# Top-two mixture of experts, gated causal attention, second mixture of experts

A Trainium2 kernel in raw Bass, and a series of changes to it. Each change is traced through the code, then its result is given.

The kernel runs a mixture-of-experts layer, an attention layer and a second mixture-of-experts layer over activations held in SBUF in `x_all`. In a mixture layer the tensor engine multiplies each 128-row tile by eight experts into two PSUM banks, `y_low` and `y_high`, alternating between two pairs of banks. The vector engine chains the gated `y_low` experts through `lower`, the scalar engine scales the `y_high` experts into `scaled`, GPSIMD sums those into `upper`, and `finish` adds both into `x_all`. Steps handle groups of four tiles in a software pipeline, with gating for the next group and normalisation for the one after it running alongside. Each engine has its own queue, and counted semaphores order the handovers and, with queue order, the buffer reuse.

## The inputs

The reference program's inputs, by name, type and shape:

~~~text
L0_attn_x: float32 [16, 256, 128]
L0_attn_Wq: float32 [128, 128]
L0_attn_Wk: float32 [128, 128]
L0_attn_Wv: float32 [128, 128]
L0_attn_Wo: float32 [128, 128]
L0_attn_Wf: float32 [128, 16]
L0_ffn_Wg: float32 [128, 8]
L0_ffn_We: float32 [8, 128, 128]
L0_ffn_be: float32 [8, 128]
~~~

## The kernel

This version passes the check below. Parts that the changes do not touch are left out, as marked.

~~~python
import concourse.bass as bass
from concourse import mybir
from contextlib import ExitStack
FP32 = mybir.dt.float32
FP32R = mybir.dt.float32r
BF16 = mybir.dt.bfloat16
U32 = mybir.dt.uint32
ALU = mybir.AluOpType
ACT = mybir.ActivationFunctionType
AX = mybir.AxisListType
P = 128
EPS = 1e-5
BANK = 512
def at_least(eng, sem, value):
    if isinstance(value, int) and value <= 0:
        return
    eng.wait_ge(sem, value)
def wait_apart(eng, sem, value, counted):
    eng.wait_ge(sem, value)
    eng.sem_inc(counted, 1)
def run_steps(eng, step, first, last, body, unroll, after=None):
    lo, hi = body
    for i in range(first, lo):
        step(i, i)
        if after is not None:
            after(i)
    with eng.Fori(0, (hi - lo) // unroll) as k:
        for part in range(unroll):
            step(k * unroll + (lo + part), lo + part)
    for i in range(hi, last):
        step(i, i)
def run_layers(eng, moe1, attention, moe2, groups, seqs, after=None):
    def moe_steps(part, first, last, after=None):
        run_steps(eng, lambda i, s: [part(i, s, k) for k in range(4)], first, last, (2, groups - 2), 2, after)
    def beside(i_attention, moe, i_moe):
        for k in range(6):
            attention(i_attention, i_attention, k)
            if k < 4:
                moe(i_moe, i_moe, k)
# ... lines 40 to 47 left out
def constants(nc, ctx, w, c):
    sem = lambda name: ctx.enter_context(nc.semaphore(name))
    experts_in, small_in, bias_in = sem("experts_in"), sem("small_in"), sem("bias_in")
    filled, zeroed, split_hi, bias_hi = sem("filled"), sem("bias_zeroed"), sem("split_hi"), sem("bias_hi")
    pool_made, weights_split = sem("pool_made"), sem("weights_split")
    E, D = c["E"], P
    def load_weights(sp):
        sp.dma_start(c["we"][:, :, :], w["We"].rearrange("e h d -> h e d")).then_inc(experts_in, 16)
        sp.dma_start(c["wg"][:, :], w["Wg"]).then_inc(experts_in, 16)
    def load_rest(sp):
        sp.wait_ge(zeroed, 1)
        for part in range(3):
            for q in range(4):
                row = 32 * part + q * E
                sp.dma_start(c["bias"][row:row + E, q * D:(q + 1) * D], w["be"]).then_inc(bias_in, 16)
        for name in ("Wq", "Wk", "Wv", "Wo", "Wf"):
            sp.dma_start(c[name][:, :], w[name]).then_inc(small_in, 16)
    def make(pool):
        nc.gpsimd.memset(c["minus_half"][:, :], -0.5).then_inc(pool_made, 1)
        nc.gpsimd.memset(c["ident"][:, :], 0.0).then_inc(filled, 1)
        nc.gpsimd.memset(c["bias"][:, :], 0.0).then_inc(zeroed, 1)
        pool.wait_ge(filled, 1)
        nc.gpsimd.affine_select(out=c["ident"][:, :], in_=c["ident"][:, :], compare_op=ALU.not_equal, fill=1.0,
                                base=0, pattern=[[-1, P]], channel_multiplier=1).then_inc(filled, 1)
        nc.gpsimd.iota(c["expert_no"][:, :], pattern=[[1, E]], base=0, channel_multiplier=0,
                       allow_small_or_imprecise_dtypes=True).then_inc(pool_made, 1)
        pool.wait_ge(pool_made, 2)
    def split_high(act):
        nc.scalar.preload_act_table_set("natural_log_exp_and_others")
        act.wait_ge(experts_in, 16 * 2)
        nc.scalar.activation(c["we_hi"][:, :], c["we"][:, :, :].rearrange("p e d -> p (e d)"), ACT.Copy).then_inc(split_hi, 1)
        nc.scalar.activation(c["wg_hi"][:, :], c["wg"][:, :], ACT.Copy).then_inc(split_hi, 1)
    def split_low(dve):
        dve.wait_ge(split_hi, 2)
        nc.vector.tensor_tensor(c["wg_lo"][:, :], c["wg"][:, :], c["wg_hi"][:, :].bitcast(FP32), ALU.subtract)
        nc.vector.tensor_tensor(c["we_lo"][:, :], c["we"][:, :, :].rearrange("p e d -> p (e d)"),
                                c["we_hi"][:, :].bitcast(FP32), ALU.subtract).then_inc(weights_split, 1)
        dve.wait_ge(pool_made, 2)
    def split_bias(dve):
        dve.wait_ge(bias_in, 16 * 12)
        nc.vector.tensor_copy(c["bias_split"][:, :], c["bias"][:, :]).then_inc(bias_hi, 1)
        dve.wait_ge(bias_hi, 1)
        nc.vector.tensor_tensor(c["bias_split"][64:96, :], c["bias"][64:96, :],
                                c["bias_split"][64:96, :].bitcast(FP32), ALU.subtract).then_inc(bias_hi, 1)
    return dict(load_weights=load_weights, load_rest=load_rest, make=make, split_high=split_high,
                           split_low=split_low, split_bias=split_bias, filled=filled, small_in=small_in,
                           weights_split=weights_split, bias_hi=bias_hi)
def moe_tiles(nc, ctx, E, Q, D):
    sb = lambda name, shape, dt: ctx.enter_context(nc.sbuf_tensor("m_" + name, shape, dt))
# ... lines 97 to 99 left out
    rstd = sb("rstd", [P, 2, Q], FP32)
    neg_mean = sb("neg_mean", [P, 2, Q], FP32)
    shift = sb("shift", [P, 2, Q], FP32)
    xn = sb("xn", [P, Q, D], FP32)
    xt_hi = sb("xt_hi", [P, 2, Q * P], FP32R)
    xt_lo = sb("xt_lo", [P, 2, Q * P], FP32R)
    best = sb("best", [P, Q, 8], FP32)
    best_no = sb("best_no", [P, Q, 8], U32)
    gap = sb("gap", [P, Q], FP32)
    egap = sb("egap", [P, Q], FP32)
    denom = sb("denom", [P, Q], FP32)
    g1 = sb("g1", [P, Q], FP32)
    g2 = sb("g2", [P, Q], FP32)
    hot1 = sb("hot1", [P, Q, E], FP32)
    hot2 = sb("hot2", [P, Q, E], FP32)
    gates = sb("gates", [P, 2, Q, E], FP32)
    gates3 = sb("gates3", [P, 3, Q * E], FP32R)
    gates_t = sb("gates_t", [3 * Q * E, P], FP32R)
    scaled = sb("scaled", [P, 2, 4, D], FP32)
    pair = sb("pair", [P, 2, 2, D], FP32)
    upper = sb("upper", [P, 2, D], FP32)
    lower = sb("lower", [P, 2, 4, D], FP32)
    return (stats, moments, var_eps, rstd, neg_mean, shift, xn, xt_hi, xt_lo,
            best, best_no, gap, egap, denom, g1, g2, hot1, hot2,
            gates, gates3, gates_t, scaled, pair, upper, lower)
def moe_layer(nc, ctx, c, made, tiles, banks, x_all, tag, x_dram=None, out_dram=None, before=None):
    E, Q, G = c["E"], 4, x_all.shape[1] // 4
    D = P
    sem = lambda name: ctx.enter_context(nc.semaphore(tag + name))
    (stats, moments, var_eps, rstd, neg_mean, shift, xn, xt_hi, xt_lo,
     best, best_no, gap, egap, denom, g1, g2, hot1, hot2,
     gates, gates3, gates_t, scaled, pair, upper, lower) = tiles
    y_low = [banks[0], banks[2]]
    y_high = [banks[1], banks[3]]
    gate_bank = banks[4]
    gates_t_view = gate_bank[0:3 * Q * E, P:2 * P]
    xt_bank = bias_bank = banks[5]
    logits = gate_bank[:, 0:Q * E].rearrange("p (q e) -> p q e", e=E)
    x_in = sem("x_in")
    stat_done, mom_done, eps_done = sem("stat_done"), sem("mom_done"), sem("eps_done")
    rstd_done, shift_done, xn_done = sem("rstd_done"), sem("shift_done"), sem("xn_done")
    xt_ready, hi_ready, lo_ready = sem("xt_ready"), sem("hi_ready"), sem("lo_ready")
    logits_ready, chain = sem("logits_ready"), sem("gate_chain")
    no_ready, egap_ready = sem("no_ready"), sem("egap_ready")
    gates_ready, gates_t_ready, gates_t_copied = sem("gates_ready"), sem("gates_t_ready"), sem("gates_t_copied")
    bias_ready, bias_added = sem("bias_ready"), sem("bias_added")
    y_ready, high_used = sem("y_ready"), sem("high_used")
    low_chain, pair_done, upper_done, upper_used = sem("low_chain"), sem("pair_done"), sem("upper_done"), sem("upper_used")
    stored, waited = sem("stored"), sem("waited")
    CH = 8
    def load_group(sp, g):
        at_least(sp, x_in, g * 16)
        sp.dma_start(x_all[:, bass.ds(g * Q, Q), :],
                     x_dram[bass.ds(g * (Q * P), Q * P), :].rearrange("(q p) d -> p q d", p=P)).then_inc(x_in, 16)
    def store(sp):
        with sp.Fori(0, G) as g:
            sp.wait_ge(upper_used, g * Q + Q)
            sp.dma_start(out_dram[bass.ds(g * (Q * P), Q * P), :].rearrange("(q p) d -> p q d", p=P),
                         x_all[:, bass.ds(g * Q, Q), :]).then_inc(stored, 16)
        sp.wait_ge(stored, 16 * G)
    def gpsimd(pool):
        def add_upper(i, q):
            t = i * Q + q
            pool.wait_ge(high_used, t + 1)
            nc.gpsimd.tensor_tensor(pair[:, q % 2], scaled[:, q % 2, 0:2], scaled[:, q % 2, 2:4],
                                    ALU.add).then_inc(pair_done, 1)
            pool.wait_ge(pair_done, t + 1)
            at_least(pool, upper_used, t - 1)
            nc.gpsimd.tensor_tensor(upper[:, q % 2], pair[:, q % 2, 0], pair[:, q % 2, 1],
                                    ALU.add).then_inc(upper_done, 1)
        def part(i, s, q):
            N, B, b, n = s + 2 < G, 0 <= s, s % 2, i + 3
            if B:
                add_upper(i, q)
            if q == 0 and N:
                pool.wait_ge(eps_done, n)
                nc.gpsimd.tensor_tensor(rstd[:, b], var_eps[:, b], c["minus_half"][:, 0:Q],
                                        ALU.pow).then_inc(rstd_done, 1)
                pool.wait_ge(rstd_done, n)
                nc.gpsimd.tensor_tensor(shift[:, b], neg_mean[:, b], rstd[:, b], ALU.mult).then_inc(shift_done, 1)
        return part
    def scalar(act):
        def experts(i, s, q):
            t = i * Q + q
            act.wait_ge(y_ready, t + 1)
            at_least(act, pair_done, t - 1)
            for j in range(4):
                last = nc.scalar.activation(scaled[:, q % 2, j], y_high[q % 2][:, j * D:(j + 1) * D], ACT.Copy,
                                            scale=gates[:, s % 2, q, 4 + j:5 + j])
            last.then_inc(high_used, 1)
        def part(i, s, q):
            b, n = s % 2, i + 3
            N, A, B = s + 2 < G, -1 <= s and s + 1 < G, 0 <= s
            if q == 0 and B:
                act.wait_ge(gates_t_ready, i + 1)
                nc.scalar.activation(gates_t[:, :], gates_t_view, ACT.Copy).then_inc(gates_t_copied, 1)
            if q == 3 and N:
                act.wait_ge(xt_ready, n)
                nc.scalar.activation(xt_hi[:, b], xt_bank[:, :], ACT.Copy).then_inc(hi_ready, 1)
            if B:
                experts(i, s, q)
            if q == 1 and A:
                act.wait_ge(chain, (i + 1) * CH + 2)
                nc.scalar.activation(egap[:, :], gap[:, :], ACT.Exp).then_inc(egap_ready, 1)
            if q == 1 and N:
                act.wait_ge(shift_done, n)
                for k in range(Q):
                    last = nc.scalar.activation(xn[:, k], x_all[:, bass.ds((i + 2) * Q + k, 1), :].rearrange("p a d -> p (a d)"),
                                                ACT.Identity, scale=rstd[:, b, k:k + 1], bias=shift[:, b, k:k + 1])
                last.then_inc(xn_done, 1)
        return part
    def vector(dve):
        tile = lambda t: x_all[:, bass.ds(t, 1), :].rearrange("p a d -> p (a d)")
        every = c["expert_no"][:, :].unsqueeze(1).broadcast_to([P, Q, E])
        def expert(i, s, q, j):
            t = i * Q + q
            if j == 0:
                dve.wait_ge(y_ready, t + 1)
            else:
                dve.wait_ge(low_chain, t * 4 + j)
            nc.vector.scalar_tensor_tensor(out=lower[:, q % 2, j], in0=y_low[q % 2][:, j * D:(j + 1) * D],
                                           scalar=gates[:, s % 2, q, j:j + 1],
                                           in1=tile(t) if j == 0 else lower[:, q % 2, j - 1],
                                           op0=ALU.mult, op1=ALU.add).then_inc(low_chain, 1)
        def finish(t, q):
            dve.wait_ge(upper_done, t + 1)
            dve.wait_ge(low_chain, t * 4 + 4)
            nc.vector.tensor_tensor(tile(t), lower[:, q % 2, 3], upper[:, q % 2], ALU.add).then_inc(upper_used, 1)
        def link(n, k, ins):
            ins.then_inc(chain, 1)
        def after_link(n, k):
            dve.wait_ge(chain, (n - 1) * CH + k)
        def part(i, s, q):
            N, A, B = s + 2 < G, -1 <= s and s + 1 < G, 0 <= s
            a, b, m, n = (s + 1) % 2, s % 2, i + 3, i + 2
            flat = gates[:, a].rearrange("p q e -> p (q e)")
            if q == 0 and B:
                dve.wait_ge(bias_ready, i + 1)
                xg = x_all[:, bass.ds(i * Q, Q), :].rearrange("p q d -> p (q d)")
                nc.vector.tensor_tensor(xg, xg, bias_bank[:, :], ALU.add).then_inc(bias_added, 1)
            if q == 0 and N:
                if x_dram is not None:
                    dve.wait_ge(x_in, m * 16)
                else:
                    dve.wait_ge(before["x_done"], 2 * m)
                for k in range(Q):
                    last = nc.vector.bn_stats(stats[:, k], tile((i + 2) * Q + k))
                last.then_inc(stat_done, 1)
            if B:
                if q == 0:
                    dve.wait_ge(bias_added, i + 1)
                expert(i, s, q, 0)
            if q == 0 and N:
                wait_apart(dve, stat_done, m, waited)
# ... lines 254 to 261 left out
            if q == 2 and A:
# ... lines 263 to 265 left out
                dve.wait_ge(egap_ready, n)
                link(n, 3, nc.vector.tensor_scalar(denom[:, :], egap[:, :], 2.0, 2.0, ALU.mult, ALU.add))
            if q == 3 and A:
                after_link(n, 6)
                link(n, 7, nc.vector.tensor_tensor(gates[:, a], hot1[:, :, :], hot2[:, :, :], ALU.add))
            if B:
                expert(i, s, q, 1)
            if q == 0 and N:
                dve.wait_ge(mom_done, m)
                nc.vector.tensor_scalar(neg_mean[:, b], moments[:, b, :, 0], -1.0, None, ALU.mult)
                nc.vector.tensor_scalar(var_eps[:, b], moments[:, b, :, 1], EPS, None, ALU.add).then_inc(eps_done, 1)
            if q == 1 and A:
                after_link(n, 1)
# ... lines 279 to 285 left out
            if q == 3 and A:
                after_link(n, 7)
                nc.vector.tensor_copy(gates3[:, 0], flat)
                link(n, 8, nc.vector.tensor_copy(gates3[:, 2], flat))
            if B:
                expert(i, s, q, 2)
            if q == 3 and A:
                after_link(n, 8)
                nc.vector.tensor_tensor(gates3[:, 1], flat, gates3[:, 0].bitcast(FP32), ALU.subtract).then_inc(gates_ready, 1)
            if q == 3 and N:
                dve.wait_ge(hi_ready, m)
                nc.vector.tensor_tensor(xt_lo[:, b], xt_bank[:, :], xt_hi[:, b].bitcast(FP32), ALU.subtract).then_inc(lo_ready, 1)
            if B and not (s == 0 and q == 0):
                finish(i * Q + q - 1, (q - 1) % 2)
            if q == 2 and A:
                after_link(n, 4)
                nc.vector.tensor_tensor(hot1[:, :, :], hot1[:, :, :], g1[:, :].unsqueeze(2).broadcast_to([P, Q, E]), ALU.mult)
                link(n, 5, nc.vector.tensor_tensor(g2[:, :], egap[:, :], g1[:, :], ALU.mult))
            if B:
                expert(i, s, q, 3)
            if q == 2 and A:
                after_link(n, 5)
                link(n, 6, nc.vector.tensor_tensor(hot2[:, :, :], hot2[:, :, :], g2[:, :].unsqueeze(2).broadcast_to([P, Q, E]),
                                                   ALU.mult))
            if q == 3 and s == G - 1:
                finish(G * Q - 1, 1)
        return part
    def tensor(pe):
        def experts(i, s, q):
            t = i * Q + q
            b = s % 2
            at_least(pe, low_chain, (t - 1) * 4)
            at_least(pe, high_used, t - 1)
            hi, lo = xt_hi[:, b, q * P:(q + 1) * P], xt_lo[:, b, q * P:(q + 1) * P]
            H = 4 * D
            for k, (x_part, w_part) in enumerate(((hi, c["we_hi"]), (hi, c["we_lo"]), (lo, c["we_hi"]))):
                nc.tensor.matmul(y_low[q % 2][:, :], x_part, w_part[:, 0:H], start=k == 0, stop=k == 2)
                last = nc.tensor.matmul(y_high[q % 2][:, :], x_part, w_part[:, H:2 * H], start=k == 0, stop=k == 2)
            last.then_inc(y_ready, 1)
        def part(i, s, q):
            a, n = (s + 1) % 2, i + 2
            N, A, B = s + 2 < G, -1 <= s and s + 1 < G, 0 <= s
            if s == -1 and q == 0 and x_dram is not None:
                pe.wait_ge(made["weights_split"], 1)
            if s == -2 and q == 3 and x_dram is not None:
                pe.wait_ge(made["filled"], 2)
            if s == 0 and q == 0:
                if x_dram is not None:
                    pe.wait_ge(made["bias_hi"], 2)
                else:
                    pe.wait_ge(before["attn_done"], 4 * G - 1)
                    pe.wait_ge(before["wt_exp"], 2 * G * 12)
            if B:
                experts(i, s, q)
            if q == 0 and B:
                pe.wait_ge(gates_ready, i + 1)
                nc.tensor.transpose(gates_t_view, gates3[:, :, :].rearrange("p k n -> p (k n)").bitcast(FP32),
                                    c["ident"][:, :]).then_inc(gates_t_ready, 1)
                pe.wait_ge(gates_t_copied, i + 1)
                if A:
                    pe.wait_ge(lo_ready, n)
                nc.tensor.matmul(bias_bank[:, :], gates_t[:, :], c["bias_split"][:, :],
                                 start=True, stop=True).then_inc(bias_ready, 1)
            if q == 0 and A:
                pe.wait_ge(lo_ready, n)
                for k in range(Q):
                    hi, lo = xt_hi[:, a, k * P:(k + 1) * P], xt_lo[:, a, k * P:(k + 1) * P]
                    nc.tensor.matmul(logits[:, k], hi, c["wg_hi"][:, :], start=True, stop=False)
                    nc.tensor.matmul(logits[:, k], hi, c["wg_lo"][:, :], start=False, stop=False)
                    last = nc.tensor.matmul(logits[:, k], lo, c["wg_hi"][:, :], start=False, stop=True)
                last.then_inc(logits_ready, 1)
            if q == 3 and N:
                pe.wait_ge(xn_done, i + 3)
                if B:
                    pe.wait_ge(bias_added, i + 1)
                else:
                    at_least(pe, lo_ready, n)
                for k in range(Q):
                    last = nc.tensor.transpose(xt_bank[:, k * P:(k + 1) * P], xn[:, k], c["ident"][:, :])
                last.then_inc(xt_ready, 1)
        return part
    return dict(load_group=load_group, store=store, gpsimd=gpsimd, scalar=scalar, vector=vector, tensor=tensor,
                           tiles_done=upper_used, high_used=high_used)
def attention_layer(nc, ctx, c, made, banks, x_all, S_LEN, before):
    H, D = c["H"], P
    NSEQ = x_all.shape[1] // 2
    HD = D // H
    NG, NU = 4, H // 4
    ROWS = 3 * HD + 2
    KR = NG * ROWS
    KM = KR + 2
    SCALE = float(HD) ** -0.5
    N = S_LEN
    sb = lambda name, shape, dt: ctx.enter_context(nc.sbuf_tensor("a_" + name, shape, dt))
    sem = lambda name: ctx.enter_context(nc.semaphore("a_" + name))
# ... lines 381 to 431 left out
    max_in = [sem("max_in0"), sem("max_in1")]
    wt_ready, wt_exp, av_done = sem("wt_ready"), sem("wt_exp"), sem("av_done")
    out_copied, turned_ready = sem("out_copied"), sem("turned_ready")
    recip_done, attn_done = sem("recip_done"), sem("attn_done")
    attn_t_ready, attn_t_copied = sem("attn_t_ready"), sem("attn_t_copied")
    proj_ready, proj_added = sem("proj_ready"), sem("proj_added")
    dve_waited, sp_waited = sem("dve_waited"), sem("sp_waited")
    k_stored, q_stored, c_stored, w_ordered = sem("k_stored"), sem("q_stored"), sem("c_stored"), sem("w_ordered")
    LOADS = NG + 1
    raw = lambda tile: tile[(slice(None),) * len(tile.shape)].bitcast(FP32)
    q_dram = nc.dram_tensor("q_stage", (3, NG, 3 * HD, NU, N), FP32, kind="Internal").ap()
    k_dram = nc.dram_tensor("k_stage", (3, NG, ROWS, NU, N), FP32, kind="Internal").ap()
    def constant_rows(sp):
        sp.wait_ge(zeroed, 4)
        ones = ones_r[:, :].bitcast(FP32).rearrange("r (u n) -> r u n", u=NU)
        for b in range(3):
            for g in range(NG):
                sp.dma_start(raw(q_rows[b])[ROWS * g + 3 * HD:ROWS * (g + 1), NU * g:NU * (g + 1), :], ones).then_inc(ones_in, 16)
            sp.dma_start(raw(k_rows[b])[KR:KM, :, :], ones).then_inc(ones_in, 16)
    def sync(sp):
        def max_rows(i, s, t):
            for part, parts_done in enumerate((max_hi_done, max_lo_done)):
                sp.wait_ge(parts_done, i * 2 + t + 1)
                sp.dma_start(raw(q_rows[s % 3])[KR + part:KR + part + 1, :, t * P:(t + 1) * P],
                             raw(max_t[t])[:, part, :]).then_inc(max_in[t], 16)
        def step(i, s):
            if 0 <= s - 1 < NSEQ:
                max_rows(i - 1, s - 1, 1)
            if 0 <= s + 1 < NSEQ:
                b, n = (s + 1) % 3, i + 2
                if 0 <= s:
                    wait_apart(sp, scores_ready, i * 12 + 1, sp_waited)
                at_least(sp, wt_ready, (i - 1) * 12)
                sp.wait_ge(q_stored, n * 16 * 3)
                for g in range(NG):
# ... lines 467 to 485 left out
        run_steps(sp, step, -2, NSEQ + 2, (2, 2 + (NSEQ - 4) // 3 * 3), 3)
    def set_up_rows(pool, b):
        nc.gpsimd.memset(q_rows[b][:, :, :].bitcast(U32), 0).then_inc(zeroed, 1)
        nc.gpsimd.memset(v_sb[b][:, :, :, HD + 1:], 0.0)
        nc.gpsimd.memset(v_sb[b][:, :, :, HD:HD + 1], 1.0)
    def set_up_masks(pool):
        nc.gpsimd.memset(ones_r[:, :].bitcast(FP32), 1.0).then_inc(zeroed, 1)
        nc.gpsimd.memset(ones_row[:, :], 1.0)
        nc.gpsimd.memset(zero_row[:, :], 0.0)
        nc.gpsimd.memset(ident16[:, :], 0.0)
        nc.gpsimd.memset(mask16_t[:, :, :], 0.0)
        nc.gpsimd.memset(mask16[:, :, :], 0.0).then_inc(set_up, 1)
        pool.wait_ge(set_up, 1)
        nc.gpsimd.affine_select(out=ident16[:, :], in_=ident16[:, :], compare_op=ALU.not_equal, fill=1.0,
                                base=0, pattern=[[-1, P]], channel_multiplier=1)
        nc.gpsimd.affine_select(out=mask16_t[:, :, :], in_=mask16_t[:, :, :], compare_op=ALU.is_ge, fill=-1e30,
                                base=0, pattern=[[0, 4], [1, P]], channel_multiplier=-1)
        nc.gpsimd.affine_select(out=mask16[:, :, :], in_=mask16[:, :, :], compare_op=ALU.is_ge, fill=-1e30,
                                base=0, pattern=[[0, 4], [-1, P]], channel_multiplier=1).then_inc(set_up, 1)
        pool.wait_ge(set_up, 2)
    def gpsimd(pool):
        def part(i, s, j):
            if j == 0 and 0 <= s + 2 < NSEQ:
                n = i + 3
                pool.wait_ge(eps_done, n)
                nc.gpsimd.tensor_tensor(rstd[:, :], var_eps[:, :], c["minus_half"][:, 0:2], ALU.pow).then_inc(rstd_done, 1)
            if j == 5 and 0 <= s + 2 < NSEQ:
                n = i + 3
                pool.wait_ge(c_done, n)
                at_least(pool, c_stored, (n - 1) * 16 * 2)
                nc.gpsimd.tensor_tensor(c_parts[:, 0], neg_c[:, :], zero_row[:, :], ALU.add).then_inc(c_hi_done, 1)
                pool.wait_ge(c_hi_done, n)
                nc.gpsimd.tensor_tensor(c_parts[:, 1], neg_c[:, :], c_parts[:, 0].bitcast(FP32), ALU.subtract).then_inc(c_lo_done, 1)
        return part
    def order_columns(act):
        act.wait_ge(made["small_in"], 16 * 5)
        for ordered, name in ((wq_gdu, "Wq"), (wk_gdu, "Wk")):
            nc.scalar.activation(ordered[:, :].rearrange("p (g d u) -> p g d u", g=NG, u=NU),
                                 c[name][:, :].rearrange("p (g u d) -> p g d u", g=NG, u=NU), ACT.Copy).then_inc(w_ordered, 1)
    def scalar(act):
        def copy_max(i, s, t):
            act.wait_ge(max_t_ready, i * 2 + t + 1)
            at_least(act, max_in[t], i * 32)
            nc.scalar.activation(max_t[t][:, 0], side_bank[0:H, 0:P], ACT.Copy).then_inc(max_hi_done, 1)
        def exp(i, s, n):
            act.wait_ge(wt_ready, i * 12 + n + 1)
            if n % 2 == 0:
                at_least(act, av_done, i * 6 + n // 2 - 2)
            half = 4 * (n % 2)
            nc.scalar.activation(weights[n // 2 % 3][:, half:half + 4, :].rearrange("p h n -> p (h n)"),
                                 wt_bank[n % 2][:, :], ACT.Exp).then_inc(wt_exp, 1)
        def copy_out(i, s, t):
            act.wait_ge(av_done, i * 6 + (6 if t else 2))
            nc.scalar.activation(out_t[:, t], out_bank[t][:, :], ACT.Copy).then_inc(out_copied, 1)
        def part(i, s, j):
            S, X, T = 0 <= s < NSEQ, 0 <= s - 1 < NSEQ, 0 <= s - 2 < NSEQ
            V, F, n = 0 <= s + 1 < NSEQ, 0 <= s + 2 < NSEQ, i + 3
            if j == 0 and X:
                copy_max(i - 1, s - 1, 1)
            if j == 2 and V:
                act.wait_ge(v_ready, i + 2)
                at_least(act, av_done, (i - 1) * 6)
                nc.scalar.activation(v_sb[(s + 1) % 3][:, :, :, 0:HD].rearrange("p t h d -> p (t h) d"),
                                     side_bank[:, 0:2 * D].rearrange("p (n d) -> p n d", d=HD), ACT.Copy).then_inc(v_copied, 1)
            if j == 3 and S:
                copy_max(i, s, 0)
            if j == 3 and F:
                act.wait_ge(f_ready, n)
                nc.scalar.activation(f[:, :], proj_bank[0:H, 0:N], ACT.Copy).then_inc(f_copied, 1)
            if j == 4 and F:
                act.wait_ge(qk_ready, n)
                at_least(act, q_stored, (n - 1) * 16 * 3)
                at_least(act, k_stored, (n - 1) * 16 * 3)
                nc.scalar.activation(q_parts[:, 0, :], q_ps, ACT.Copy, scale=SCALE)
                nc.scalar.activation(k_parts[:, 0, :], k_ps, ACT.Copy).then_inc(qk_hi_done, 1)
            if X:
                exp(i - 1, s - 1, 2 * j)
            if j == 2 and F:
                act.wait_ge(xt_ready, n)
                nc.scalar.activation(xt[:, :], proj_bank[:, 0:N], ACT.Copy).then_inc(xt_copied, 1)
            if X:
                exp(i - 1, s - 1, 2 * j + 1)
            if j == 4 and X:
                copy_out(i - 1, s - 1, 0)
            if j == 2 and T:
                copy_out(i - 2, s - 2, 1)
            if j == 4 and F:
                act.wait_ge(neg_abs_done, n)
                nc.scalar.activation(exp_f[:, :], neg_abs[:, :], ACT.Exp).then_inc(exp_done, 1)
                act.wait_ge(exp_done, n)
                nc.scalar.activation(log_f[:, :], exp_f[:, :], ACT.Ln, bias=1.0).then_inc(log_done, 1)
            if j == 4 and T:
                act.wait_ge(attn_t_ready, i - 1)
                nc.scalar.activation(attn_t[:, :], side_bank[:, 0:N], ACT.Copy).then_inc(attn_t_copied, 1)
        return part
    def vector(dve):
        def tile(t):
            return x_all[:, bass.ds(t, 1), :].rearrange("p a d -> p (a d)")
        def row_max(i, s, p):
            dve.wait_ge(scores_ready, i * 12 + p + 1)
            t, first, heads = (0, 4 * p, 4) if p < 4 else (1, 2 * (p - 4), 2)
            nc.vector.tensor_reduce(neg_max[:, t, first:first + heads],
                                    score_bank[p % 2][:, :].rearrange("p (h n) -> p h n", h=heads),
                                    AX.X, ALU.max, negate=True).then_inc(max_done, 1)
        def low_max(i, s, t):
            dve.wait_ge(max_hi_done, i * 2 + t + 1)
            nc.vector.tensor_tensor(max_t[t][:, 1], side_bank[0:H, 0:P], max_t[t][:, 0].bitcast(FP32),
                                    ALU.subtract).then_inc(max_lo_done, 1)
        def normalise(i, s, t):
            dve.wait_ge(turned_ready, i * 2 + t + 1)
            out = out_bank[t][:, :].rearrange("p (n r) -> p n r", r=32)
            nc.vector.reciprocal(recip[:, t], out[:, :, HD]).then_inc(recip_done, 1)
            dve.wait_ge(recip_done, i * 2 + t + 1)
            nc.vector.tensor_tensor(attn[:, t].rearrange("p (g u) d -> p u g d", u=NU),
                                    out[:, :, 0:HD].rearrange("p (u g) d -> p u g d", u=NU),
                                    recip[:, t].rearrange("p (u g) -> p u g", u=NU).unsqueeze(3).broadcast_to([P, NU, NG, HD]),
                                    ALU.mult).then_inc(attn_done, 1)
        def part(i, s, j):
            S, X, T, F = 0 <= s < NSEQ, 0 <= s - 1 < NSEQ, 0 <= s - 2 < NSEQ, 0 <= s + 2 < NSEQ
            n = i + 3
            if S:
                row_max(i, s, 2 * j)
            if j == 0 and X:
                low_max(i - 1, s - 1, 1)
            if S:
                row_max(i, s, 2 * j + 1)
            if j == 0 and F:
                if s <= 0:
                    dve.wait_ge(before["tiles_done"], 2 * (s + 3) if s < 0 else 2 * NSEQ)
                for t in range(2):
                    last = nc.vector.bn_stats(stats[:, t], tile((i + 2) * 2 + t))
                last.then_inc(stat_done, 1)
                wait_apart(dve, stat_done, n, dve_waited)
                for t in range(2):
                    last = nc.vector.bn_aggr(moments[:, t], stats[:, t])
                last.then_inc(mom_done, 1)
                dve.wait_ge(mom_done, n)
                nc.vector.tensor_scalar(var_eps[:, :], moments[:, :, 1], EPS, None, ALU.add).then_inc(eps_done, 1)
            if j == 1 and F:
                dve.wait_ge(rstd_done, n)
                for t in range(2):
                    last = nc.vector.tensor_scalar(xn[:, t], tile((i + 2) * 2 + t), moments[:, t, 0:1], rstd[:, t:t + 1],
                                                   ALU.subtract, ALU.mult)
                last.then_inc(xn_done, 1)
            if j == 3 and S:
                low_max(i, s, 0)
            if j == 3 and F:
                dve.wait_ge(f_copied, n)
                nc.vector.scalar_tensor_tensor(out=neg_abs[:, :], in0=f[:, :], scalar=-1.0, in1=f[:, :],
                                               op0=ALU.mult, op1=ALU.min).then_inc(neg_abs_done, 1)
            if j == 3 and T:
                normalise(i - 2, s - 2, 1)
            if j == 4 and F:
                dve.wait_ge(qk_hi_done, n)
                nc.vector.scalar_tensor_tensor(out=q_parts[:, 1, :], in0=q_ps, scalar=SCALE,
                                               in1=q_parts[:, 0, :].bitcast(FP32), op0=ALU.mult, op1=ALU.subtract).then_inc(qk_lo_done, 1)
                nc.vector.tensor_tensor(k_parts[:, 1, :], k_ps, k_parts[:, 0, :].bitcast(FP32),
                                        ALU.subtract).then_inc(qk_lo_done, 1)
            if j == 5 and F:
                dve.wait_ge(log_done, n)
                nc.vector.scalar_tensor_tensor(out=log_sig[:, :], in0=f[:, :], scalar=0.0, in1=log_f[:, :],
                                               op0=ALU.min, op1=ALU.subtract).then_inc(log_sig_done, 1)
                dve.wait_ge(log_sig_done, n)
                at_least(dve, c_lo_done, n - 1)
                nc.vector.tensor_tensor_scan(neg_c[:, :], ones_row[:, :], log_sig[:, :], 0.0,
                                             ALU.mult, ALU.subtract).then_inc(c_done, 1)
            if j == 5 and X:
                normalise(i - 1, s - 1, 0)
            if j == 5 and T:
                dve.wait_ge(proj_ready, i - 1)
                pair = x_all[:, bass.ds((i - 2) * 2, 2), :].rearrange("p t d -> p (t d)")
                nc.vector.tensor_tensor(pair, pair, side_bank[:, 0:2 * D], ALU.add).then_inc(proj_added, 1)
        return part
    def tensor(pe):
        def scores(i, s, p):
            at_least(pe, max_done, i * 12 + p - 1)
            b, bank = s % 3, score_bank[p % 2]
            t, first, heads = (0, 4 * p, 4) if p < 4 else (1, 2 * (p - 4), 2)
            keys = (t + 1) * P
            for n in range(heads):
                h = first + n
                nc.tensor.matmul(bank[:, n * keys:(n + 1) * keys], q_rows[b][0:KR, h, t * P:(t + 1) * P],
                                 k_rows[b][0:KR, h % NU, 0:keys], start=n == 0, stop=False, skip_group_check=True)
            own = bank[:, :].rearrange("p (h n) -> p h n", h=heads)[:, :, keys - P:keys]
            nc.tensor.matmul(own, ident16[:, :], mask16[:, 0:heads, :], start=False, stop=True,
                             skip_group_check=True).then_inc(scores_ready, 1)
# ... lines 672 to 685 left out
        def times_v(i, s, k):
            pe.wait_ge(wt_exp, i * 12 + 2 * k + 2)
            if k == 0:
                at_least(pe, attn_done, i * 2 - 1)
# ... lines 690 to 698 left out
        def turn_out(i, s, t):
            pe.wait_ge(out_copied, i * 2 + t + 1)
            for u in range(NU):
                last = nc.tensor.transpose(out_bank[t][:, u * P:(u + 1) * P], out_t[:, t, u * P:(u + 1) * P], c["ident"][:, :])
            last.then_inc(turned_ready, 1)
        def turn_max(i, s, t):
            pe.wait_ge(max_done, i * 12 + (12 if t else 4))
            nc.tensor.transpose(side_bank[0:H, 0:P], neg_max[:, t],
                                c["ident"][:, :]).then_inc(max_t_ready, 1)
        def part(i, s, j):
            S, X, T = 0 <= s < NSEQ, 0 <= s - 1 < NSEQ, 0 <= s - 2 < NSEQ
# ... lines 710 to 712 left out
            if s == 0 and j == 0:
                pe.wait_ge(set_up, 2)
                pe.wait_ge(ones_in, 16 * 3 * (NG + 1))
                pe.wait_ge(before["tiles_done"], 2 * NSEQ)
                pe.wait_ge(before["high_used"], 2 * NSEQ)
            if j == 0 and S:
                pe.wait_ge(rows_in, (i + 1) * 16 * LOADS)
# ... lines 720 to 754 left out
            if j == 4 and T:
# ... lines 756 to 759 left out
                else:
                    pe.wait_ge(proj_added, i - 2)
                pe.wait_ge(attn_done, (i - 1) * 2)
                for t in range(2):
                    last = nc.tensor.transpose(side_bank[:, t * P:(t + 1) * P],
# ... lines 765 to 787 left out
def program(nc, x, Wq, Wk, Wv, Wo, Wf, Wg, We, be, out):
    B, N, D = x.shape
    H, E = Wf.shape[1], Wg.shape[1]
    T = B * N // P
    x_rows = x.rearrange("b n d -> (b n) d")
    out_rows = out.rearrange("b n d -> (b n) d")
    with ExitStack() as ctx:
        sb = lambda name, shape, dt: ctx.enter_context(nc.sbuf_tensor(name, shape, dt))
        banks = [ctx.enter_context(nc.psum_tensor(f"bank{i}", [P, BANK], FP32)) for i in range(8)]
# ... lines 797 to 810 left out
        Q, G = 4, T // 4
# ... lines 812 to 818 left out
        def _(sp):
            moe1["load_group"](sp, 0)
            made["load_weights"](sp)
            moe1["load_group"](sp, 1)
            made["load_rest"](sp)
            with sp.Fori(2, G) as g:
                moe1["load_group"](sp, g)
            attention["constant_rows"](sp)
            attention["sync"](sp)
            moe2["store"](sp)
        @block.gpsimd
        def _(pool):
            made["make"](pool)
            def after(i):
                if i < 1:
                    attention["set_up_rows"](pool, i + 2)
                else:
                    attention["set_up_masks"](pool)
            run_layers(pool, moe1["gpsimd"](pool), attention["gpsimd"](pool), moe2["gpsimd"](pool), G, B, after)
        @block.scalar
        def _(act):
            made["split_high"](act)
            def after(i):
                if i == -1:
                    attention["order_columns"](act)
            run_layers(act, moe1["scalar"](act), attention["scalar"](act), moe2["scalar"](act), G, B, after)
        @block.vector
        def _(dve):
            def after(i):
                if i == -2:
                    made["split_low"](dve)
                if i == -1:
                    made["split_bias"](dve)
            run_layers(dve, moe1["vector"](dve), attention["vector"](dve), moe2["vector"](dve), G, B, after)
        @block.tensor
        def _(pe):
            run_layers(pe, moe1["tensor"](pe), attention["tensor"](pe), moe2["tensor"](pe), G, B)
_INS = ["L0_attn_x", "L0_attn_Wq", "L0_attn_Wk", "L0_attn_Wv", "L0_attn_Wo", "L0_attn_Wf",
        "L0_ffn_Wg", "L0_ffn_We", "L0_ffn_be"]
def kernel(**inputs):
# ... lines 859 to 864 left out
    for name in _INS:
        a = _np.ascontiguousarray(inputs[name])
        arrays[f"in_{name}"] = a
        args.append(nc.dram_tensor(f"in_{name}", a.shape, _mybir.dt.from_np(a.dtype), kind="ExternalInput").ap())
    x = arrays["in_L0_attn_x"]
    args.append(nc.dram_tensor("out_x", x.shape, _mybir.dt.from_np(x.dtype), kind="ExternalOutput").ap())
# ... lines 871 to 874 left out
~~~

## The check

Each version is built for the chip and then run in the instruction-level simulator with its race detector on. The run must end, and the outputs must be finite and agree with the reference within bounds. A version can fail by a data race (a PSUM bank conflict among them), a semaphore race, a deadlock, NaN or inf, wrong values, a read of memory that it has not written, or a refusal by the build. The simulator fills memory that was never written with NaN and refuses most reads of bytes that still belong to an earlier tile.

## Change 1, to the kernel above

~~~diff
--- before.py
+++ after.py
@@ -10,6 +10,7 @@
 AX = mybir.AxisListType
 P = 128
 EPS = 1e-5
+LOW = 3
 BANK = 512
 def at_least(eng, sem, value):
     if isinstance(value, int) and value <= 0:
@@ -115,20 +116,21 @@
     gates = sb("gates", [P, 2, Q, E], FP32)
     gates3 = sb("gates3", [P, 3, Q * E], FP32R)
     gates_t = sb("gates_t", [3 * Q * E, P], FP32R)
-    scaled = sb("scaled", [P, 2, 4, D], FP32)
+    scaled = sb("scaled", [P, 2, E - LOW, D], FP32)
     pair = sb("pair", [P, 2, 2, D], FP32)
+    four = sb("four", [P, 2, D], FP32)
     upper = sb("upper", [P, 2, D], FP32)
-    lower = sb("lower", [P, 2, 4, D], FP32)
+    lower = sb("lower", [P, 2, LOW, D], FP32)
     return (stats, moments, var_eps, rstd, neg_mean, shift, xn, xt_hi, xt_lo,
             best, best_no, gap, egap, denom, g1, g2, hot1, hot2,
-            gates, gates3, gates_t, scaled, pair, upper, lower)
+            gates, gates3, gates_t, scaled, pair, four, upper, lower)
 def moe_layer(nc, ctx, c, made, tiles, banks, x_all, tag, x_dram=None, out_dram=None, before=None):
     E, Q, G = c["E"], 4, x_all.shape[1] // 4
     D = P
     sem = lambda name: ctx.enter_context(nc.semaphore(tag + name))
     (stats, moments, var_eps, rstd, neg_mean, shift, xn, xt_hi, xt_lo,
      best, best_no, gap, egap, denom, g1, g2, hot1, hot2,
-     gates, gates3, gates_t, scaled, pair, upper, lower) = tiles
+     gates, gates3, gates_t, scaled, pair, four, upper, lower) = tiles
     y_low = [banks[0], banks[2]]
     y_high = [banks[1], banks[3]]
     gate_bank = banks[4]
@@ -144,7 +146,8 @@
     gates_ready, gates_t_ready, gates_t_copied = sem("gates_ready"), sem("gates_t_ready"), sem("gates_t_copied")
     bias_ready, bias_added = sem("bias_ready"), sem("bias_added")
     y_ready, high_used = sem("y_ready"), sem("high_used")
-    low_chain, pair_done, upper_done, upper_used = sem("low_chain"), sem("pair_done"), sem("upper_done"), sem("upper_used")
+    low_chain, pair_done, four_done = sem("low_chain"), sem("pair_done"), sem("four_done")
+    upper_done, upper_used = sem("upper_done"), sem("upper_used")
     stored, waited = sem("stored"), sem("waited")
     CH = 8
     def load_group(sp, g):
@@ -164,8 +167,10 @@
             nc.gpsimd.tensor_tensor(pair[:, q % 2], scaled[:, q % 2, 0:2], scaled[:, q % 2, 2:4],
                                     ALU.add).then_inc(pair_done, 1)
             pool.wait_ge(pair_done, t + 1)
+            nc.gpsimd.tensor_tensor(four[:, q % 2], pair[:, q % 2, 0], pair[:, q % 2, 1], ALU.add).then_inc(four_done, 1)
+            pool.wait_ge(four_done, t + 1)
             at_least(pool, upper_used, t - 1)
-            nc.gpsimd.tensor_tensor(upper[:, q % 2], pair[:, q % 2, 0], pair[:, q % 2, 1],
+            nc.gpsimd.tensor_tensor(upper[:, q % 2], four[:, q % 2], scaled[:, q % 2, 4],
                                     ALU.add).then_inc(upper_done, 1)
         def part(i, s, q):
             N, B, b, n = s + 2 < G, 0 <= s, s % 2, i + 3
@@ -182,10 +187,13 @@
         def experts(i, s, q):
             t = i * Q + q
             act.wait_ge(y_ready, t + 1)
-            at_least(act, pair_done, t - 1)
-            for j in range(4):
-                last = nc.scalar.activation(scaled[:, q % 2, j], y_high[q % 2][:, j * D:(j + 1) * D], ACT.Copy,
-                                            scale=gates[:, s % 2, q, 4 + j:5 + j])
+            at_least(act, upper_done, t - 1)
+            for e in (*range(4, E), 3):
+                y = y_low[q % 2] if e < 4 else y_high[q % 2]
+                if e == 3:
+                    act.wait_ge(low_chain, t * LOW + LOW)
+                last = nc.scalar.activation(scaled[:, q % 2, e - LOW], y[:, e % 4 * D:(e % 4 + 1) * D], ACT.Copy,
+                                            scale=gates[:, s % 2, q, e:e + 1])
             last.then_inc(high_used, 1)
         def part(i, s, q):
             b, n = s % 2, i + 3
@@ -216,15 +224,15 @@
             if j == 0:
                 dve.wait_ge(y_ready, t + 1)
             else:
-                dve.wait_ge(low_chain, t * 4 + j)
+                dve.wait_ge(low_chain, t * LOW + j)
             nc.vector.scalar_tensor_tensor(out=lower[:, q % 2, j], in0=y_low[q % 2][:, j * D:(j + 1) * D],
                                            scalar=gates[:, s % 2, q, j:j + 1],
                                            in1=tile(t) if j == 0 else lower[:, q % 2, j - 1],
                                            op0=ALU.mult, op1=ALU.add).then_inc(low_chain, 1)
         def finish(t, q):
             dve.wait_ge(upper_done, t + 1)
-            dve.wait_ge(low_chain, t * 4 + 4)
-            nc.vector.tensor_tensor(tile(t), lower[:, q % 2, 3], upper[:, q % 2], ALU.add).then_inc(upper_used, 1)
+            dve.wait_ge(low_chain, t * LOW + LOW)
+            nc.vector.tensor_tensor(tile(t), lower[:, q % 2, LOW - 1], upper[:, q % 2], ALU.add).then_inc(upper_used, 1)
         def link(n, k, ins):
             ins.then_inc(chain, 1)
         def after_link(n, k):
@@ -301,8 +309,6 @@
                 after_link(n, 4)
                 nc.vector.tensor_tensor(hot1[:, :, :], hot1[:, :, :], g1[:, :].unsqueeze(2).broadcast_to([P, Q, E]), ALU.mult)
                 link(n, 5, nc.vector.tensor_tensor(g2[:, :], egap[:, :], g1[:, :], ALU.mult))
-            if B:
-                expert(i, s, q, 3)
             if q == 2 and A:
                 after_link(n, 5)
                 link(n, 6, nc.vector.tensor_tensor(hot2[:, :, :], hot2[:, :, :], g2[:, :].unsqueeze(2).broadcast_to([P, Q, E]),
@@ -314,7 +320,7 @@
         def experts(i, s, q):
             t = i * Q + q
             b = s % 2
-            at_least(pe, low_chain, (t - 1) * 4)
+            at_least(pe, low_chain, (t - 1) * LOW)
             at_least(pe, high_used, t - 1)
             hi, lo = xt_hi[:, b, q * P:(q + 1) * P], xt_lo[:, b, q * P:(q + 1) * P]
             H = 4 * D
~~~

The change moves expert 3 from the vector engine to the scalar engine, sizes `lower` and `scaled` by `LOW`, and adds a `four` stage on GPSIMD before `upper`. Two things are to be checked: whether every `low_chain` wait matches `LOW` increments per tile, and whether each `scaled` slot stays intact until GPSIMD has read it, as the `upper_done` wait must ensure.

`low_chain` is incremented only by `expert`, and the call with j = 3 is gone, so a tile gives three increments. At tile t the calls with j = 1 and 2 wait for 3t + 1 and 3t + 2, the counts their predecessors supply. `finish` and the scalar engine's `e == 3` read wait for 3t + 3. The third call needs nothing from that read: `finish` in the same part is for tile t - 1 and comes after it. On the tensor engine `(t - 1) * LOW` covers tiles through t - 2, and `high_used` at t - 1, now carried by the expert 3 read, frees both banks. Every count matches.

`experts` fills slots 1 to 4 from experts 4 to 7 and slot 0 from expert 3, five slots for `E - LOW` = 5. GPSIMD reads slots 0 to 3 in the `pair` addition and slot 4 in the `upper` addition, which is issued after waits on `pair_done` and `four_done`. `upper_done` at t - 1 therefore means that all reads for tile t - 2, the previous user of slot `q % 2`, have completed. The scalar engine waits for it before its first write.

Verdict: it passes the check.

Result: the version passed the check.

## Change 2, to the kernel above

~~~diff
--- before.py
+++ after.py
@@ -329,12 +329,9 @@
                 pe.wait_ge(made["weights_split"], 1)
             if s == -2 and q == 3 and x_dram is not None:
                 pe.wait_ge(made["filled"], 2)
-            if s == 0 and q == 0:
-                if x_dram is not None:
-                    pe.wait_ge(made["bias_hi"], 2)
-                else:
-                    pe.wait_ge(before["attn_done"], 4 * G - 1)
-                    pe.wait_ge(before["wt_exp"], 2 * G * 12)
+            if s == 0 and q == 0 and x_dram is None:
+                pe.wait_ge(before["attn_done"], 4 * G - 1)
+                pe.wait_ge(before["wt_exp"], 2 * G * 12)
             if B:
                 experts(i, s, q)
             if q == 0 and B:
@@ -344,9 +341,11 @@
                 pe.wait_ge(gates_t_copied, i + 1)
                 if A:
                     pe.wait_ge(lo_ready, n)
+                if s == 0 and x_dram is not None:
+                    pe.wait_ge(made["bias_hi"], 2)
                 nc.tensor.matmul(bias_bank[:, :], gates_t[:, :], c["bias_split"][:, :],
                                  start=True, stop=True).then_inc(bias_ready, 1)
-            if q == 0 and A:
+            if q == 1 and A:
                 pe.wait_ge(lo_ready, n)
                 for k in range(Q):
                     hi, lo = xt_hi[:, a, k * P:(k + 1) * P], xt_lo[:, a, k * P:(k + 1) * P]
~~~

The change moves the first layer's `bias_hi` wait to just before the bias matmul and issues the logits matmuls at `q == 1` instead of `q == 0`. Two things are to be checked: whether `bias_split` is complete before the matmul into `bias_bank` reads it, and whether `logits_ready` can be reached without work queued behind the vector engine's wait for it.

`split_bias` writes `bias_split` twice: the `tensor_copy` raises `bias_hi` to 1, a wait for 1 follows, and the subtraction into rows 64 to 95 raises it to 2. The tensor engine reads it in the matmul into `bias_bank`. The wait for 2 now stands directly ahead of that matmul at `s == 0`, the first step where `B` holds, and later bias matmuls queue behind it. `experts`, now ahead of the wait, reads `we_hi` and `we_lo`, which `weights_split` covered at `s == -1`. The operand is complete.

Ahead of the logits in step i, this layer's tensor queue waits for `gates_ready` i + 1 and `lo_ready` i + 2, both raised at `q == 3` of vector step i - 1. `gates_t_copied` i + 1 comes from the scalar engine's first work of step i, which needs only the transpose. `experts` at q = 1 has t = 4i + 1, so it asks for `low_chain` 16i and `high_used` 4i, the tiles of earlier steps. None of these comes from vector work in step i, nor does the `bias_hi` 2 that step 0 of the first layer waits for, so the vector engine's wait for `logits_ready` closes no circle. `gates_t_copied` also means that the scalar engine has read `gates_t_view` out of `gate_bank` before the logits matmuls write to that bank.

Verdict: it passes the check.

Result: the version passed the check.

## Change 3, on top of change 1

~~~diff
--- before.py
+++ after.py
@@ -167,10 +167,8 @@
             nc.gpsimd.tensor_tensor(pair[:, q % 2], scaled[:, q % 2, 0:2], scaled[:, q % 2, 2:4],
                                     ALU.add).then_inc(pair_done, 1)
             pool.wait_ge(pair_done, t + 1)
-            nc.gpsimd.tensor_tensor(four[:, q % 2], pair[:, q % 2, 0], pair[:, q % 2, 1], ALU.add).then_inc(four_done, 1)
-            pool.wait_ge(four_done, t + 1)
             at_least(pool, upper_used, t - 1)
-            nc.gpsimd.tensor_tensor(upper[:, q % 2], four[:, q % 2], scaled[:, q % 2, 4],
+            nc.gpsimd.tensor_tensor(upper[:, q % 2], pair[:, q % 2, 0], pair[:, q % 2, 1],
                                     ALU.add).then_inc(upper_done, 1)
         def part(i, s, q):
             N, B, b, n = s + 2 < G, 0 <= s, s % 2, i + 3
~~~

The change removes the `four` addition and its `four_done` wait from `add_upper`, and forms `upper` from the two halves of `pair`. Two things are to be checked: whether `upper` includes every slot of `scaled` that the scalar engine's `experts` fills, and whether `pair_done` and `upper_done` still order the reads of `pair` and `scaled` against their writes.

In the scalar engine's `experts`, the loop `for e in (*range(4, E), 3)` writes `scaled[:, q % 2, e - LOW]`. With eight experts and `LOW` = 3, experts 4, 5, 6 and 7 land in slots 1, 2, 3 and 4, and expert 3 in slot 0. The `pair` addition takes slots 0:2 and 2:4, giving experts 3 + 5 and 4 + 6. `upper` is now `pair[:, q % 2, 0]` plus `pair[:, q % 2, 1]`, which is experts 3, 4, 5 and 6. No remaining line reads slot 4. The vector chain in `lower` holds experts 0, 1 and 2, so expert 7 enters neither sum.

The ordering still holds. `pool.wait_ge(pair_done, t + 1)` puts the `pair` result ahead of `upper`, and `upper_done` at t - 1 shows tile t - 2's reads of `pair` and slots 0 to 3 complete before those slots are rewritten.

The loss is therefore purely numerical and finite. `finish` writes `lower` plus `upper` into `x_all`, so every token with a nonzero gate for expert 7 loses one of its two expert terms. This happens in both mixture layers, and `store` sends the result to the output.

Verdict: it gives wrong values.

Result: the version gave wrong values.

~~~text
output 0 (16, 256, 128): relative error 2.101e-01 (under 2e-2 is asked for); farthest at (8, 134, 54): -0.011010989546775818 for -3.1294655799865723
~~~
